# A change to a kernel

A Trainium2 kernel in raw Bass. Each change is traced through the code before it is run; then its result is given, and at the end why.

## The inputs

The reference program's inputs, by name, type and shape:

~~~text
L0_attn_x: float32 [2, 2048, 128]
L0_attn_a_param: float32 [128]
L0_attn_w_in: float32 [8, 16, 16]
L0_attn_w_a: float32 [8, 16, 16]
L0_ffn_proj: float32 [128, 16]
L0_ffn_C1: float32 [16, 64]
L0_ffn_Win1: float32 [129, 64]
L0_ffn_Wout1: float32 [512, 64]
L0_ffn_C2: float32 [16, 64]
L0_ffn_Win2: float32 [513, 64]
L0_ffn_Wout2: float32 [128, 64]
L1_attn_in_proj_weight: float32 [384, 128]
L1_attn_in_proj_bias: float32 [384]
L1_attn_out_w: float32 [128, 128]
L1_attn_out_b: float32 [128]
L1_ffn_sim_matrix: float32 [128, 16]
L1_ffn_gates: float32 [16]
L1_ffn_q_proj: float32 [16, 128, 64]
L1_ffn_k_proj: float32 [16, 128, 64]
L1_ffn_v_proj: float32 [16, 128, 64]
L1_ffn_o_proj: float32 [16, 64, 128]
~~~

## The kernel

This version passes the check below. Parts that the changes do not touch are left out, as marked.

~~~python
from contextlib import ExitStack, contextmanager
import numpy as np
import concourse.bass as bass
from concourse import mybir
STAGES = 6
B, T, D = 2, 2048, 128
P = 128
TILES = B * T // P
ROW_TILES = T // P
CT = 4
CHUNK = CT * P
CHUNKS = TILES // CT
E, R, O = 16, 64, 512
# ... lines 14 to 18 left out
HD = 64
QKV = 3 * HD
ACT_GROUPS = (0, 2, 5)
DVE_GROUPS = tuple(g for g in range(E // 2) if g not in ACT_GROUPS)
ACC = 2 * len(DVE_GROUPS)
PROD = 2 * len(ACT_GROUPS)
# ... lines 25 to 28 left out
UNITS = [(i, k, min(k + 8, i + 1)) for i in range(ROW_TILES) for k in range(0, i + 1, 8)]
PAIRS = ROW_TILES // 2
TURNS = [(a, g) for a in range(PAIRS) for g in range(a + 1)]
KIND = ("ffn", "lru", "ffn", "moe", "mha", "moe")
REP = (0, 0, 1, 0, 0, 1)
# ... lines 34 to 40 left out
def after(c):
    return c + (1 + HEAD)
def free(c):
    return c + (1 + HEAD - 2)
def counted(s):
    return REP[s] * CHUNKS, REP[s] * TILES
def last_unit(i):
    return max(u for u, unit in enumerate(UNITS) if unit[0] == i)
def schedule():
    order = []
    for a in range(PAIRS + 1):
        mine = [m for m, turn in enumerate(TURNS) if turn[0] == a - 1]
        rest = [("fold", a - 2)] if a >= 2 else []
        rest += [("turn", m) for m in mine[:2]]
        for n, m in enumerate(mine):
            rest += [("turn", t) for t in mine[n + 2:n + 3]] + [("mix", m)]
        half = len(rest) // 2
        for i, part in ((2 * a, rest[:half]), (2 * a + 1, rest[half:])):
            order += [("scores", u) for u, unit in enumerate(UNITS) if unit[0] == i] + part
    return order + [("fold", PAIRS - 1)]
ORDER = schedule()
EXP_DELAY = 2
SLOTS = [event for event in ORDER if event[0] in ("turn", "fold")]
# ... lines 64 to 69 left out
def turn_tiles(m):
    return 3 if TURNS[m][0] == TURNS[m][1] else 4
# ... lines 72 to 87 left out
def program(nc, x_in, out, w):
    ctx = ExitStack()
    with ctx:
# ... lines 91 to 93 left out
        def sem(name, stage=None):
            name = name if stage is None else f"{KIND[stage]}_{name}"
            if name not in sems:
                sems[name] = ctx.enter_context(nc.semaphore(name))
            return sems[name]
        X = sb("X", [P, TILES, D])
# ... lines 100 to 120 left out
        stats = sb("stats", [P, TILES, 6])
        mean = sb("mean", [P, TILES])
        rstd = sb("rstd", [P, TILES])
        var = sb("var", [P, TILES])
        st_a = sb("st_a", [P, TILES])
        st_b = sb("st_b", [P, TILES])
        inv_norm = sb("inv_norm", [P, TILES])
        xn = sb("xn", [P, 2, CT, D])
        gate = sb("gate", [P, TILES, E])
# ... lines 130 to 145 left out
        lg = room_sb("lg", [P, TILES, E])
        srt = room_sb("srt", [P, TILES, E])
        e1 = room_sb("e1", [P, TILES, E])
        e2 = room_sb("e2", [P, TILES, E])
        e3 = room_sb("e3", [P, TILES, E])
        e4 = room_sb("e4", [P, TILES, E])
# ... lines 152 to 185 left out
        qkv = sb("qkv", [P, TILES, QKV])
# ... lines 187 to 189 left out
        v_s = sb("v_s", [P, ROW_TILES, 2 * HD], F32R)
# ... lines 191 to 198 left out
        row_sum = sb("row_sum", [P, ROW_TILES, 2])
        inv_sum = sb("inv_sum", [P, ROW_TILES])
# ... lines 201 to 211 left out
        def over_e(a):
            return a.unsqueeze(2).broadcast_to([P, a.shape[1], E])
# ... lines 214 to 235 left out
        def _(pool):
# ... lines 237 to 245 left out
            for s in (3,):
                for name in ("qkv_done", "rw_ready"):
                    pool.sem_inc(sem(name, s), HEAD)
            def normalised(s, c, par):
                C0 = counted(s)[0]
                pool.wait_ge(sem("xt_done", s), free(C0 + c))
                nc.gpsimd.tensor_tensor(xn[:, par], X[:, bass.ds(CT * c, CT), :],
                                        mean[:, bass.ds(CT * c, CT)].unsqueeze(2).broadcast_to([P, CT, D]),
                                        ALU.subtract).then_inc(sem("xn_mid", s), 1)
                pool.wait_ge(sem("xn_mid", s), after(C0 + c))
                nc.gpsimd.tensor_tensor(xn[:, par], xn[:, par],
                                        rstd[:, bass.ds(CT * c, CT)].unsqueeze(2).broadcast_to([P, CT, D]),
# ... lines 258 to 263 left out
            def ffn(s):
                C0, N0 = counted(s)
# ... lines 266 to 274 left out
                with pool.Fori(0, CHUNKS // 2) as i:
                    for par in range(2):
                        c = 2 * i + par
                        pool.wait_ge(sem("at_done", s), free(C0 + c))
                        for at in (0, 2 * E):
                            last = nc.gpsimd.tensor_copy(a_s[:, par, :, at:at + E], gate[:, bass.ds(CT * c, CT), :])
# ... lines 281 to 285 left out
            def experts(s):
                C0, N0 = counted(s)
# ... lines 288 to 291 left out
                own.did(nc.gpsimd.memset(row_sum[:, :, :], 0.0))
                own.settle()
                def gather(c, par, t):
                    n, q = CT * c + t, t % 2
                    pool.wait_ge(sem("prod_done", s), PROD * CT * c + (PROD * (N0 + t) + 2 * PROD))
                    own.did(nc.gpsimd.tensor_tensor(prod[:, q, 2:4, :], prod[:, q, 2:4, :], prod[:, q, 4:6, :], ALU.add))
                    own.settle()
                    pool.wait_ge(sem("acc_done", s), ACC * CT * c + (ACC * (N0 + t) + 2 * ACC))
                    own.did(nc.gpsimd.tensor_tensor(prod[:, q, 2:4, :], prod[:, q, 2:4, :], acc[:, q, :, :], ALU.add))
                    own.settle()
                    nc.gpsimd.tensor_tensor(qkv[:, bass.ds(n, 1), :].rearrange("p o d -> p (o d)"), prod[:, q, 2, :], prod[:, q, 3, :],
                                            ALU.add).then_inc(sem("qkv_done", s), 1)
# ... lines 304 to 314 left out
                with pool.Fori(0, B) as b:
                    pool.wait_ge(sem("rw_scaled", s), REP[s] * B + b + 1)
                    for k in range(per_row):
                        c, par = per_row * b + k, k % 2
                        pool.wait_ge(sem("rwt_done", s), free(C0 + c))
                        for at in (0, 2 * E):
                            last = nc.gpsimd.tensor_copy(rw_s[:, par, :, at:at + E], gate[:, bass.ds(CT * c, CT), :])
                        last.then_inc(sem("rw_ready", s), 1)
            def heads(s):
                C0, N0 = counted(s)
# ... lines 325 to 328 left out
                def normalised_pair(j, par):
                    pool.wait_ge(sem("xt_done", s), free(C0 + j))
                    part = X_rows[:, :, bass.ds(j, 1), :].rearrange("p b o d -> p b (o d)")
                    nc.gpsimd.tensor_tensor(xn[:, par, 0:2, :], part, mean_r[:, :, bass.ds(j, 1)].broadcast_to([P, B, D]),
                                            ALU.subtract).then_inc(sem("xn_mid", s), 1)
                    pool.wait_ge(sem("xn_mid", s), after(C0 + j))
                    nc.gpsimd.tensor_tensor(xn[:, par, 0:2, :], xn[:, par, 0:2, :], rstd_r[:, :, bass.ds(j, 1)].broadcast_to([P, B, D]),
                                            ALU.mult).then_inc(sem("xn_ready", s), 1)
                    nc.gpsimd.tensor_tensor(part, part, wt["b_out"][:, :].unsqueeze(1).broadcast_to([P, B, D]),
                                            ALU.add).then_inc(sem("x_biased", s), 1)
                def second_value(j, par):
                    pool.wait_ge(sem("hv_ready", s), after(C0 + j))
                    value = hq[:, par, 1, 2 * D:3 * D].rearrange("p (h d) -> p h d", h=HEADS).unsqueeze(1)
                    nc.gpsimd.tensor_tensor(hp[:, 1].rearrange("p t (h d) -> p t h d", h=HEADS),
                                            value.broadcast_to([P, 2, HEADS, D // HEADS]),
                                            hw[:, par, 1].unsqueeze(3).broadcast_to([P, 2, HEADS, D // HEADS]),
# ... lines 345 to 349 left out
                with pool.Fori(0, ROW_TILES // 2 - 2) as i:
# ... lines 351 to 353 left out
                for j in range(ROW_TILES - 3, ROW_TILES):
# ... lines 355 to 359 left out
        def _(pe):
# ... lines 361 to 393 left out
            def ffn(s):
                C0, N0 = counted(s)
# ... lines 396 to 429 left out
                def hidden(c, j):
                    for m, part in enumerate((wo1_h, wo1_l)):
                        last = nc.tensor.matmul(bank(j)[:, :], part[:, j * P:(j + 1) * P], z1_r[:, bass.ds(CHUNK * c, CHUNK)],
# ... lines 433 to 467 left out
            def recurrence(s):
                C0, N0 = counted(s)
# ... lines 470 to 483 left out
            def experts(s):
                C0, N0 = counted(s)
# ... lines 486 to 495 left out
                def bank_left(c, t, g):
                    other = g - RING if g >= RING else g + RING
                    mine, name, per = (ACT_GROUPS, "prod_done", PROD) if other in ACT_GROUPS else (DVE_GROUPS, "acc_done", ACC)
                    this_tile = per if g >= RING else 0
                    pe.wait_ge(sem(name, s), per * CT * c + (per * (N0 + t) + this_tile + 2 * (mine.index(other) + 1)))
# ... lines 501 to 528 left out
                with pe.Fori(0, B) as b:
                    U0, M0, A0 = (REP[s] * B + b) * len(UNITS), (REP[s] * B + b) * len(TURNS), (REP[s] * B + b) * PAIRS
# ... lines 531 to 542 left out
                    def scores(u):
                        i, k0, k1 = UNITS[u]
                        pe.wait_ge(sem("exp_done", s), free(U0 + u))
# ... lines 546 to 555 left out
                    def slot_left(event):
                        kind, n = slot_before(event)
                        if kind == "turn":
                            pe.wait_ge(sem("pt_lo", s), after(M0 + n))
                        if kind == "fold":
                            pe.wait_ge(sem("at_copied", s), after(A0 + n))
                    def turn(m):
                        a, g = TURNS[m]
                        if g == 0:
                            pe.wait_ge(sem("exp_done", s), after(U0 + last_unit(2 * a + 1)))
                        slot_left(("turn", m))
                        at = 0
                        for k in (2 * g, 2 * g + 1):
                            for i in (2 * a, 2 * a + 1):
                                if k <= i:
                                    last = nc.tensor.transpose(bank(slot_bank(("turn", m)))[:, at:at + P], prob[:, i % 4, k * P:(k + 1) * P], ident[:, :])
                                    at += P
                        last.then_inc(sem("pt_done", s), 1)
                    def mix(m):
                        a, g = TURNS[m]
                        pe.wait_ge(sem("pt_lo", s), after(M0 + m))
                        if m == 0:
                            pe.wait_ge(sem("v_lo", s), REP[s] * B + b + 1)
                        if g == 0:
                            pe.wait_ge(sem("ot_copied", s), free(A0 + a + 1))
                        at = 0
                        for k in (2 * g, 2 * g + 1):
                            n = 2 * P if k <= 2 * a else P
                            for m2, part in enumerate(pt[m % 3]):
                                last = nc.tensor.matmul(bank(6)[:, 2 * P - n:2 * P], v_s[:, k, :], part[:, at:at + n],
                                                        start=(k == 0 and m2 == 0), stop=(k == 2 * a + 1 and m2 == 1))
                            at += n
                        if g == a:
                            last.then_inc(sem("ot_done", s), 1)
                    def fold(a):
                        pe.wait_ge(sem("ot_copied", s), after(A0 + a))
# ... lines 592 to 600 stand in the diff
                        pe.wait_ge(sem("rwt_lo", s), free(C0 + c))
                        carry_wait(pe)
                        for t in range(CT):
                            last = nc.tensor.transpose(bank(par)[0:4 * E, t * P:(t + 1) * P], rw_s[:, par, t, :], ident[:, :])
                        last.then_inc(sem("rwt_done", s), 1)
                    def spread(k, g):
                        n = (E // 2) * (C0 + per_row * b)
                        if g == 0:
                            pe.wait_ge(sem("rwt_lo", s), after(C0 + per_row * b + k))
# ... lines 610 to 623 stand in the diff
                            elif k + 1 < per_row:
                                spread(k + 1, g + 2 - E // 2)
                            if g == 1 and k + 1 < per_row:
                                weights(k + 1)
                            pe.wait_ge(sem("mx_done", s), n + ((E // 2) * (k + 1) + g + 1))
                            for t in range(CT):
                                last = nc.tensor.matmul(bank(6 + par)[:, t * D:(t + 1) * D], mx_s[:, g % RING, t * P:(t + 1) * P],
                                                        wt["wo"][:, g, :], start=(g == 0 and t == 0), stop=(g == E // 2 - 1 and t == CT - 1),
                                                        skip_group_check=True)
                            last.then_inc(sem("og_done", s), 1)
            def heads(s):
                C0, N0 = counted(s)
                def to_xt(j, par):
                    pe.wait_ge(sem("xn_ready", s), after(C0 + j))
                    pe.wait_ge(sem("xt_copied", s), free(C0 + j + 1))
                    for t in range(2):
                        last = nc.tensor.transpose(bank(0)[:, t * P:(t + 1) * P], xn[:, par, t, :], ident[:, :])
                    last.then_inc(sem("xt_done", s), 1)
                def project(j, par):
                    pe.wait_ge(sem("xt_copied", s), after(C0 + j))
                    pe.wait_ge(sem("hq_copied", s), free(C0 + j))
                    for t in range(2):
                        nc.tensor.matmul(bank(2 + 2 * par + t)[:, 0:3 * D], xt[:, par, t * P:(t + 1) * P], wt["w_qkv"][:, :],
                                         start=True, stop=False)
                        last = nc.tensor.matmul(bank(2 + 2 * par + t)[:, 0:3 * D], h_one[:, :], hb[:, :], start=False, stop=True)
                    last.then_inc(sem("hq_done", s), 1)
                def attended(j, par):
                    pe.wait_ge(sem("ho_ready", s), after(C0 + j))
                    pe.wait_ge(sem("ot_copied", s), free(C0 + j + 1))
# ... lines 653 to 671 left out
                with pe.Fori(0, ROW_TILES // 2 - 2) as i:
# ... lines 673 to 678 left out
                for j in range(ROW_TILES - 3, ROW_TILES):
                    if j + 2 < ROW_TILES:
# ... lines 681 to 683 left out
                output(ROW_TILES - 1, 1)
# ... lines 685 to 692 left out
        def _(act):
            for s in (0,):
                for name in ("xt_copied", "u_copied", "at_copied", "g2_copied"):
# ... lines 696 to 698 left out
            for s in (3,):
                for name in ("xt_copied", "ge_done", "qt_hi", "kt_hi", "exp_done", "pt_hi", "ot_copied", "at_copied", "rwt_hi"):
# ... lines 701 to 718 left out
            def norm(s):
                C0, N0 = counted(s)
# ... lines 721 to 731 left out
            def ffn(s):
                C0, N0 = counted(s)
                norm(s)
                to_xt = copy_xt(s, "u_done")
                def first(c, par, ahead=True):
# ... lines 737 to 739 left out
                    nc.scalar.activation(big_a[:, bass.ds(CHUNK * c, CHUNK)], bank(4 + par)[:, :], ACT.Identity,
# ... lines 741 to 751 left out
                def high_weights(c, par):
                    act.wait_ge(sem("at_done", s), after(C0 + c))
                    act.wait_ge(sem("g_done", s), free(C0 + c))
                    nc.scalar.activation(at_r[:, par, :], bank(par)[0:4 * E, :], ACT.Copy).then_inc(sem("at_copied", s), 1)
                def second(c, par, ahead):
# ... lines 757 to 759 left out
                    nc.scalar.activation(big_b[:, bass.ds(CHUNK * c, CHUNK)], bank(4 + par)[:, :], ACT.Copy).then_inc(sem("g2_copied", s), 1)
# ... lines 761 to 771 left out
            def recurrence(s):
                C0, N0 = counted(s)
                norm(s)
                act.preload_act_table(ACT.Exp)
                def gates(c, par):
                    tok = bass.ds(CHUNK * c, CHUNK)
# ... lines 778 to 790 left out
                def roots(c, par):
                    tok = bass.ds(CHUNK * c, CHUNK)
                    nc.scalar.activation(big_b[:, tok], big_b[:, tok], ACT.Sqrt, scale=-1.0, bias=one_col).then_inc(sem("m_done", s), 1)
                pair_loop(CHUNKS // 2, roots)
            def experts(s):
                C0, N0 = counted(s)
# ... lines 797 to 799 left out
                    act.wait_ge(sem("gd_ready", s), after(C0 + c))
                    nc.scalar.activation(ge[:, par], ge[:, par], ACT.Exp).then_inc(sem("ge_done", s), 1)
                def copy(c, par):
                    act.wait_ge(sem("xt_done", s), after(C0 + c))
                    act.wait_ge(sem("y_done", s), YC * c + YC * (C0 + 1))
                    nc.scalar.activation(xt_h[:, par, :], bank(par)[:, :], ACT.Copy).then_inc(sem("xt_copied", s), 1)
                def products(c, par, t):
                    act.wait_ge(sem("qkv_done", s), CT * c + free(N0 + t))
                    for m, g in enumerate(ACT_GROUPS):
                        act.wait_ge(sem("y_done", s), YC * c + ((E // 2) * (N0 + t) + g + 1 + 2 * YC))
                        for h in range(2):
                            e = 2 * g + h
                            nc.scalar.activation(prod[:, t % 2, 2 * m + h, :], bank(4 + g % RING)[:, h * QKV:(h + 1) * QKV], ACT.Copy,
                                                 scale=gate_s[:, par, t, e:e + 1]).then_inc(sem("prod_done", s), 1)
                def main(c, par, ahead):
                    if ahead:
                        copy(c + 1, 1 - par)
                    act.wait_ge(sem("rw_done", s), after(C0 + c))
                    for t in range(CT):
                        products(c, par, t)
                        if ahead and t == 2:
                            expo(c + 1, 1 - par)
                copy(0, 0)
                expo(0, 0)
                with act.Fori(0, CHUNKS // 2 - 1) as i:
                    for par in range(2):
                        main(2 * i + par, par, True)
                main(CHUNKS - 2, 0, True)
                main(CHUNKS - 1, 1, False)
# ... lines 829 to 835 stand in the diff
                        act.wait_ge(sem("qkt_done", s), after(C0 + c))
                        nc.scalar.activation(q_t[:, k * CHUNK:(k + 1) * CHUNK], bank(par)[:, :], ACT.Copy).then_inc(sem("qt_hi", s), 1)
                        nc.scalar.activation(k_h[:, k * CHUNK:(k + 1) * CHUNK], bank(2 + par)[:, :], ACT.Copy).then_inc(sem("kt_hi", s), 1)
                    def probabilities(u):
                        i, k0, k1 = UNITS[u]
                        if k0 == 0:
                            act.wait_ge(sem("max_ready", s), after(N0 + ROW_TILES * b + i))
                        nc.scalar.activation(prob[:, i % 4, k0 * P:k1 * P], bank(2 * (u % 2), 2)[:, 0:(k1 - k0) * P], ACT.Exp,
                                             scale=HD ** -0.5, bias=neg_max[:, i % 4:i % 4 + 1],
                                             accum_out=row_sum[:, i, k0 // 8:k0 // 8 + 1]).then_inc(sem("exp_done", s), 1)
                    def high_part(m):
                        act.wait_ge(sem("pt_done", s), after(M0 + m))
                        width = P * turn_tiles(m)
                        nc.scalar.activation(pt[m % 3][0][:, 0:width], bank(slot_bank(("turn", m)))[:, 0:width], ACT.Copy).then_inc(sem("pt_hi", s), 1)
                    def halves(a):
                        act.wait_ge(sem("ot_done", s), after(A0 + a))
                        act.wait_ge(sem("at_done", s), free(A0 + a))
                        nc.scalar.activation(o_s[:, a % 2, :], bank(6)[:, 0:2 * P], ACT.Copy).then_inc(sem("ot_copied", s), 1)
                    def attention(a):
                        act.wait_ge(sem("at_done", s), after(A0 + a))
# ... lines 856 to 862 stand in the diff
                                    probabilities(u)
                                due, turns = [], 0
                            due.append(n)
                        if kind == "turn":
                            if TURNS[n][1] == 0 and last_unit(2 * TURNS[n][0] + 1) in due:
                                for u in due:
                                    probabilities(u)
                                due = []
                            high_part(n)
                            turns += 1
                            if turns >= EXP_DELAY and due:
                                probabilities(due.pop(0))
                        if kind == "fold":
                            attention(n)
# ... lines 877 to 882 stand in the diff
                        nc.scalar.activation(rw_t[:, par, :], bank(par)[0:4 * E, :], ACT.Copy).then_inc(sem("rwt_hi", s), 1)
            def heads(s):
                C0, N0 = counted(s)
                norm(s)
                act.preload_act_table(ACT.Exp)
                def to_xt(j, par):
                    act.wait_ge(sem("xt_done", s), after(C0 + j))
                    act.wait_ge(sem("hq_done", s), free(C0 + j))
                    nc.scalar.activation(xt[:, par, 0:2 * P], bank(0)[:, 0:2 * P], ACT.Copy).then_inc(sem("xt_copied", s), 1)
                def copy_qkv(j, par):
                    act.wait_ge(sem("hq_done", s), after(C0 + j))
                    act.wait_ge(sem("ho_ready", s), free(C0 + j))
                    nc.scalar.activation(hq[:, par], bank(2 + 2 * par, 2).rearrange("p (t e) -> p t e", t=2)[:, :, 0:3 * D], ACT.Copy).then_inc(sem("hq_copied", s), 1)
                def weights(j, par):
                    act.wait_ge(sem("hd_ready", s), after(C0 + j))
                    nc.scalar.activation(hw[:, par], hw[:, par], ACT.Exp).then_inc(sem("hw_done", s), 1)
                def copy_attended(j, par):
                    act.wait_ge(sem("ot_done", s), after(C0 + j))
                    act.wait_ge(sem("out_done", s), free(C0 + j))
                    nc.scalar.activation(ot_s[:, par], bank(1)[:, 0:2 * P].rearrange("p (t d) -> p t d", t=2), ACT.Copy).then_inc(sem("ot_copied", s), 1)
                to_xt(0, 0)
                to_xt(1, 1)
                copy_qkv(0, 0)
                to_xt(2, 0)
                copy_qkv(1, 1)
                weights(0, 0)
                to_xt(3, 1)
                weights(1, 1)
                copy_qkv(2, 0)
                copy_attended(0, 0)
                with act.Fori(0, ROW_TILES // 2 - 2) as i:
# ... lines 914 to 919 left out
                for j in range(ROW_TILES - 3, ROW_TILES):
                    if j + 1 < ROW_TILES:
                        weights(j + 1, 1 - j % 2)
                    if j + 2 < ROW_TILES:
# ... lines 924 to 929 left out
        def _(dve):
# ... lines 931 to 944 left out
            def then(instruction):
                own.did(instruction)
                own.settle()
# ... lines 948 to 951 left out
            def setup():
# ... lines 953 to 957 left out
                then(v.scalar_tensor_tensor(sp_t[:, 3:4], a[:, :], 0.0, sp_t[:, 2:3], ALU.max, ALU.add))
# ... lines 959 to 961 left out
                own.did(v.tensor_scalar(sgate[:, :], sim_t[:, 1, :], 0.5, 0.5, ALU.mult, ALU.add))
# ... lines 963 to 965 left out
                then(v.reciprocal(sim_t[:, 0, :], sim_t[:, 0, :]))
# ... lines 967 to 978 left out
            def norm(s):
                C0, N0 = counted(s)
                own.settle()
                m_even, m_odd = stats[:, :, 1], stats[:, :, 4]
                own.did(v.tensor_tensor(mean[:, :], m_even, m_odd, ALU.add))
                own.did(v.tensor_tensor(st_a[:, :], m_even, m_odd, ALU.subtract))
                then(v.tensor_tensor(st_b[:, :], stats[:, :, 2], stats[:, :, 5], ALU.add))
                own.did(v.tensor_scalar(mean[:, :], mean[:, :], 0.5, None, ALU.mult))
                then(v.scalar_tensor_tensor(st_a[:, :], st_a[:, :], 0.25, st_a[:, :], ALU.mult, ALU.mult))
                then(v.scalar_tensor_tensor(st_a[:, :], st_b[:, :], 1.0 / D, st_a[:, :], ALU.mult, ALU.add))
                if s in (3, 5):
                    own.did(v.tensor_scalar(st_b[:, :], st_a[:, :], float(D), None, ALU.mult))
                v.tensor_scalar(var[:, :], st_a[:, :], LN_EPS, None, ALU.add).then_inc(sem("var_ready", s), 1)
                dve.wait_ge(sem("sd_ready", s), REP[s] + 1)
                v.reciprocal(rstd[:, :], var[:, :]).then_inc(sem("norm_ready", s), 1)
                if s in (3, 5):
# ... lines 995 to 997 left out
                    then(v.reciprocal(inv_norm[:, :], st_b[:, :]))
            def add_to_x(s, c, par, source, scale, tiles=CT):
                C0 = counted(s)[0]
                part = X[:, bass.ds(tiles * c, tiles), :].rearrange("p t d -> p (t d)")
                v.scalar_tensor_tensor(part, source, scale, part, ALU.mult, ALU.add).then_inc(sem("x_added", s), 1)
                dve.wait_ge(sem("x_added", s), after(C0 + c))
                for t in range(tiles):
                    own.did(v.bn_stats(stats[:, bass.ds(tiles * c + t, 1), :].rearrange("p o k -> p (o k)"),
                                       X[:, bass.ds(tiles * c + t, 1), :].rearrange("p o d -> p (o d)")))
            def ffn(s):
                C0, N0 = counted(s)
# ... lines 1009 to 1011 left out
                def sort(c, par):
                    some = slice(0, CT * E)
                    dve.wait_ge(sem("lg_done", s), after(C0 + c))
                    own.did(v.tensor_copy(lg[:, bass.ds(CT * c, CT), :], bank(2 + par)[:, some].rearrange("p (t e) -> p t e", t=CT)))
# ... lines 1016 to 1027 left out
                    own.did(v.tensor_copy(srt[:, bass.ds(CT * c, CT), :], srt_s[:, par]))
# ... lines 1029 to 1031 left out
                ks = k_row[:, :].unsqueeze(1).broadcast_to([P, TILES, E])
                iks = inv_k[:, :].unsqueeze(1).broadcast_to([P, TILES, E])
# ... lines 1034 to 1039 left out
                v.tensor_scalar(st_a[:, :], st_a[:, :], 1.0 / E, LN_EPS, ALU.mult, ALU.add).then_inc(sem("lv_ready", s), 1)
                dve.wait_ge(sem("ls_ready", s), REP[s] + 1)
                then(v.reciprocal(st_a[:, :], st_a[:, :]))
# ... lines 1043 to 1049 left out
                own.did(v.tensor_tensor_scan(e1[:, :, :].rearrange(flat), seg[:, :], srt[:, :, :].rearrange(flat), 0.0, ALU.mult, ALU.add))
                then(v.tensor_tensor(e2[:, :, :], srt[:, :, :], srt[:, :, :], ALU.mult))
                own.did(v.tensor_tensor(e1[:, :, :], e1[:, :, :], iks, ALU.mult))
                then(v.tensor_tensor_scan(e3[:, :, :].rearrange(flat), seg[:, :], e2[:, :, :].rearrange(flat), 0.0, ALU.mult, ALU.add))
# ... lines 1054 to 1057 left out
                then(v.tensor_scalar(e4[:, :, :], e4[:, :, :], -1.0, 1.0, ALU.mult, ALU.add))
# ... lines 1059 to 1069 left out
                v.tensor_tensor(gate[:, :, :], lg[:, :, :], lg[:, :, :], ALU.mult).then_inc(sem("entmax_done", s), 1)
                def first(c, par):
                    tok = bass.ds(CHUNK * c, CHUNK)
# ... lines 1073 to 1077 left out
                def low_weights(c, par):
                    dve.wait_ge(sem("at_copied", s), after(C0 + c))
# ... lines 1080 to 1096 left out
                def second(c, par):
                    dve.wait_ge(sem("z2_done", s), after(C0 + c))
                    dve.wait_ge(sem("out_done", s), free(C0 + c))
                    v.scalar_tensor_tensor(z2_s[:, par, :], bank(4 + par)[:, :], wt["b2"][:, :],
                                           big_b[:, bass.ds(CHUNK * c, CHUNK)], ALU.add, ALU.mult).then_inc(sem("z2_ready", s), 1)
                def add(c, par):
                    dve.wait_ge(sem("out_done", s), after(C0 + c))
                    add_to_x(s, c, par, bank(6 + par), 0.5)
                def chunk(c, par, behind):
                    for j in range(OC):
                        high_part(c + 1, j)
                        if behind and j == 1:
                            add(c - 1, 1 - par)
# ... lines 1110 to 1116 left out
                add(CHUNKS - 2, 0)
                second(CHUNKS - 1, 1)
                add(CHUNKS - 1, 1)
            def recurrence(s):
                C0, N0 = counted(s)
# ... lines 1122 to 1127 left out
                def gated(c, par):
                    dve.wait_ge(sem("tx_done", s), after(C0 + c))
                    dve.wait_ge(sem("xt_copied", s), after(C0 + c))
                    v.scalar_tensor_tensor(big_c[:, bass.ds(CHUNK * c, CHUNK)], tx_s[:, par, :], 1.0, xt[:, par, :],
                                           ALU.add, ALU.mult).then_inc(sem("bx_done", s), 1)
# ... lines 1133 to 1142 left out
                with own.loop(0, B, per_row * (1 + CT)) as b:
                    def recur(k):
                        c, par = per_row * b + k, k % 2
                        tok = bass.ds(CHUNK * c, CHUNK)
# ... lines 1147 to 1150 left out
                        v.tensor_tensor_scan(y_s[:, par, :], big_a[:, tok], big_c[:, tok],
                                             0.0 if k == 0 else y_s[:, 1 - par, CHUNK - 1:CHUNK],
                                             ALU.mult, ALU.add).then_inc(sem("y_ready", s), 1)
                    def add(k):
                        dve.wait_ge(sem("yt_done", s), after(C0 + per_row * b + k))
                        add_to_x(s, per_row * b + k, k % 2, bank(6 + k % 2), 1.0)
                    for k in range(per_row):
                        recur(k)
                        if k:
                            add(k - 1)
                    add(per_row - 1)
            def experts(s):
                C0, N0 = counted(s)
# ... lines 1164 to 1166 left out
                def route(c, par, step):
                    t1, t2 = m8[:, par, :, 0], m8[:, par, :, 1]
                    own.settle()
                    if step == 0:
                        dve.wait_ge(sem("lg_done", s), after(C0 + c))
                        v.tensor_tensor(gl[:, :, :], bank(2 + par)[:, some].rearrange("p (t e) -> p t e", t=CT),
                                        inv_norm[:, bass.ds(CT * c, CT)].unsqueeze(2).broadcast_to([P, CT, E]),
                                        ALU.mult).then_inc(sem("lg_copied", s), 1)
                    elif step == 1:
                        dve.wait_ge(sem("lg_copied", s), after(C0 + c))
                        own.did(v.tensor_tensor(gl[:, :, :], gl[:, :, :], sgate[:, :].unsqueeze(1).broadcast_to([P, CT, E]), ALU.subtract))
# ... lines 1178 to 1187 left out
                    elif step == 4:
                        v.tensor_tensor(ge[:, par], g1[:, :, :], over_e(gc[:, 0, :]), ALU.subtract).then_inc(sem("gd_ready", s), 1)
                        own.did(v.tensor_scalar(gc[:, 1, :], gc[:, 1, :], 1.0, None, ALU.add))
                        own.did(v.tensor_tensor(g2[:, :, :], gl[:, :, :], over_e(t2), ALU.is_gt))
                        own.did(v.tensor_tensor_scan(g4[:, :, :].rearrange(flat), seg[:, some], g3[:, :, :].rearrange(flat), 0.0, ALU.mult, ALU.add))
# ... lines 1193 to 1196 left out
                    elif step == 7:
                        own.did(v.tensor_tensor(g3[:, :, :], g3[:, :, :], g2[:, :, :], ALU.add))
                    elif step == 8:
                        own.did(v.tensor_tensor(g3[:, :, :], g3[:, :, :], over_e(gc[:, 2, :]), ALU.mult))
                    elif step == 9:
                        own.did(v.scalar_tensor_tensor(g3[:, :, :], gl[:, :, :], 0.0, g3[:, :, :], ALU.is_gt, ALU.add))
# ... lines 1203 to 1207 left out
                    elif step == 12:
                        own.did(v.reciprocal(gc[:, 3, :], gc[:, 3, :]))
                    elif step == 13:
                        v.tensor_tensor(gate_s[:, par], g3[:, :, :], over_e(gc[:, 3, :]), ALU.mult).then_inc(sem("rw_done", s), 1)
                    elif step == 14:
                        dve.wait_ge(sem("rw_done", s), after(C0 + c))
                        own.did(v.tensor_copy(gate[:, bass.ds(CT * c, CT), :], gate_s[:, par]))
                ROUTE_STEPS = 15
                ROUTE = 1 + CT + 5 + 3 + 5 + 3 + 1
                def combine(c, par, t, between=None):
                    q = t % 2
                    dve.wait_ge(sem("qkv_done", s), CT * c + free(N0 + t))
                    for m, g in enumerate(DVE_GROUPS):
                        dve.wait_ge(sem("y_done", s), YC * c + ((E // 2) * (N0 + t) + g + 1 + 2 * YC))
                        for h in range(2):
# ... lines 1223 to 1225 left out
                            if m == 0:
                                dve.wait_ge(sem("prod_done", s), PROD * CT * c + (PROD * (N0 + t) + PROD + h + 1))
                                last = v.scalar_tensor_tensor(acc[:, q, h, :], y, weight, prod[:, q, h, :], ALU.mult, ALU.add)
                            else:
                                dve.wait_ge(sem("acc_done", s), ACC * CT * c + (ACC * (N0 + t) + ACC + 2 * m - 1 + h))
                                last = v.scalar_tensor_tensor(acc[:, q, h, :], y, weight, acc[:, q, h, :], ALU.mult, ALU.add)
# ... lines 1232 to 1244 left out
                                for step in range(ROUTE_STEPS):
                                    if step * (CT - 1) * groups // ROUTE_STEPS == (t - 1) * groups + m:
                                        route(c + 1, 1 - par, step)
                        combine(c, par, t, between if ahead else None)
                dve.wait_ge(sem("sim_ready"), 1)
                low_part(0, 0)
                for step in range(ROUTE_STEPS):
                    route(0, 0, step)
                with own.loop(0, CHUNKS // 2 - 1, 2 * ROUTE) as i:
                    for par in range(2):
                        main(2 * i + par, par, True)
                main(CHUNKS - 2, 0, True)
                main(CHUNKS - 1, 1, False)
                per_row = T // CHUNK
                with own.loop(0, B, len(UNITS) + 2 + CHUNKS // 2 * CT) as b:
                    M0 = (REP[s] * B + b) * len(TURNS)
                    U0 = (REP[s] * B + b) * len(UNITS)
                    def twice(k):
                        c, par = per_row * b + k, k % 2
                        dve.wait_ge(sem("qkt_done", s), free(C0 + c))
                        for copy in range(2):
                            last = v.tensor_copy(qk_s[:, par, :, :, copy, :],
                                                 qkv[:, bass.ds(CT * c, CT), 0:2 * HD].rearrange("p t (m d) -> p t m d", m=2))
                        last.then_inc(sem("qk_ready", s), 1)
                    def low_parts(k):
                        c, par = per_row * b + k, k % 2
                        cols = slice(k * CHUNK, (k + 1) * CHUNK)
                        dve.wait_ge(sem("qt_hi", s), after(C0 + c))
# ... lines 1273 to 1279 stand in the diff
                    v.tensor_tensor(v_s[:, :, HD:2 * HD], qkv[:, bass.ds(ROW_TILES * b, ROW_TILES), 2 * HD:QKV], v_s[:, :, 0:HD].bitcast(F32),
                                    ALU.subtract).then_inc(sem("v_lo", s), 1)
                    for k in range(per_row):
                        low_parts(k)
                        if k + 2 < per_row:
                            twice(k + 2)
                    def unit_maximum(u):
                        dve.wait_ge(sem("s_done", s), after(U0 + u))
                        i, k0, k1 = UNITS[u]
                        own.did(v.tensor_reduce(row_max[:, u % 4:u % 4 + 1], bank(2 * (u % 2), 2)[:, 0:(k1 - k0) * P], AX.X, ALU.max))
                        if u == last_unit(i):
                            own.settle()
                            neg = neg_max[:, i % 4:i % 4 + 1]
                            maxima = [row_max[:, w % 4:w % 4 + 1] for w, unit in enumerate(UNITS) if unit[0] == i]
                            if len(maxima) == 1:
                                last = v.tensor_scalar(neg, maxima[0], -(HD ** -0.5), None, ALU.mult)
                            else:
                                last = v.tensor_scalar(neg, maxima[0], maxima[1], -(HD ** -0.5), ALU.max, ALU.mult)
                            last.then_inc(sem("max_ready", s), 1)
                    def low_turn(m):
                        width = P * turn_tiles(m)
# ... lines 1301 to 1316 stand in the diff
                        v.tensor_tensor(rw_t[2 * E:4 * E, par, :], bank(par)[2 * E:4 * E, :], rw_t[2 * E:4 * E, par, :].bitcast(F32),
                                        ALU.subtract).then_inc(sem("rwt_lo", s), 1)
                    def add(k):
                        dve.wait_ge(sem("og_done", s), (E // 2) * (C0 + per_row * b) + (E // 2) * (k + 2))
                        add_to_x(s, per_row * b + k, k % 2, bank(6 + k % 2), 0.5)
                    weights(0)
                    dve.wait_ge(sem("at_copied", s), after((REP[s] * B + b) * PAIRS + PAIRS - 1))
                    for k in range(per_row):
                        n = (E // 2) * (C0 + per_row * b)
                        for g in range(E // 2):
                            dve.wait_ge(sem("bc_done", s), n + ((E // 2) * (k + 1) + g + 1))
                            dve.wait_ge(sem("og_done", s), n + ((E // 2) * (k + 1) + g + 1 - RING))
                            v.tensor_tensor(mx_s[:, g % RING, :], bank(2 + g % RING)[:, :], att_t[:, k * CHUNK:(k + 1) * CHUNK],
                                            ALU.mult).then_inc(sem("mx_done", s), 1)
                            if g == 2 and k:
                                add(k - 1)
                            if g == 4 and k + 1 < per_row:
                                weights(k + 1)
                    add(per_row - 1)
            def heads(s):
                C0, N0 = counted(s)
                own.did(v.tensor_copy(hb[:, :], wt["b_qkv"]))
                own.did(v.tensor_copy(h_one[:, :], wt["fold"][:, 0:1].broadcast_to([P, P])))
                own.settle()
                v.tensor_tensor(hb[HD:P, :], wt["b_qkv"][HD:P, :], hb[HD:P, :].bitcast(F32), ALU.subtract).then_inc(sem("hb_ready"), 1)
                norm(s)
                scaling = (D // HEADS) ** -0.5
                hd = D // HEADS
                def steps(j, par, ahead=True, here=True, behind=True):
                    q, k = hq[:, 1 - par, :, 0:D], hq[:, 1 - par, :, D:2 * D]
                    value = hq[:, par, 0, 2 * D:3 * D].rearrange("p (h d) -> p h d", h=HEADS).unsqueeze(1)
# ... lines 1348 to 1350 left out
                    if here:
                        dve.wait_ge(sem("hw_done", s), after(C0 + j))
                        v.tensor_tensor(hr[:, 1], hw[:, par, 0], hw[:, par, 1], ALU.add).then_inc(sem("hw_steps"), 1)
                    if ahead:
                        own.settle()
                        own.did(v.tensor_tensor(hp[:, 2:4].rearrange("p a t d -> p (a t) d")[:, 1:3, :], q,
                                                hp[:, 2, 0, :].unsqueeze(1).broadcast_to([P, 2, D]), ALU.mult))
                    if here:
                        dve.wait_ge(sem("hw_steps"), 3 * j + 1)
                        v.reciprocal(hr[:, 1], hr[:, 1]).then_inc(sem("hw_steps"), 1)
# ... lines 1361 to 1363 left out
                    if here:
                        dve.wait_ge(sem("hw_steps"), 3 * j + 2)
                        v.tensor_tensor(hw[:, par], hw[:, par], hr[:, 1].unsqueeze(1).broadcast_to([P, 2, 2, HEADS]), ALU.mult).then_inc(sem("hv_ready", s), 1)
# ... lines 1367 to 1370 left out
                    if here:
                        dve.wait_ge(sem("hv_ready", s), after(C0 + j))
                        v.tensor_tensor(hp[:, 0].rearrange("p t (h d) -> p t h d", h=HEADS), value.broadcast_to([P, 2, HEADS, hd]),
                                        hw[:, par, 0].unsqueeze(3).broadcast_to([P, 2, HEADS, hd]), ALU.mult).then_inc(sem("hw_steps"), 1)
                    if behind:
                        put_out(j - 1, 1 - par)
                    if here:
# ... lines 1378 to 1380 left out
                        v.tensor_tensor(ho[:, par], hp[:, 0], hp[:, 1], ALU.add).then_inc(sem("ho_ready", s), 1)
                def put_out(j, par):
                    dve.wait_ge(sem("out_done", s), after(C0 + j))
                    dve.wait_ge(sem("x_biased", s), after(C0 + j))
                    part = X_rows[:, :, bass.ds(j, 1), :].rearrange("p b o d -> p b (o d)")
                    v.tensor_tensor(part, bank(6 + par)[:, 0:2 * D].rearrange("p (t d) -> p t d", t=2), part,
                                    ALU.add).then_inc(sem("x_added", s), 1)
                    dve.wait_ge(sem("x_added", s), after(C0 + j))
                    for r in range(B):
                        own.did(v.bn_stats(stats[:, bass.ds(ROW_TILES * r + j, 1), :].rearrange("p o k -> p (o k)"),
                                           X[:, bass.ds(ROW_TILES * r + j, 1), :].rearrange("p o d -> p (o d)")))
                steps(-1, 1, here=False, behind=False)
                steps(0, 0, behind=False)
                with own.loop(0, ROW_TILES // 2 - 1, 2 * (4 + B)) as i:
                    for n in (1, 2):
                        steps(2 * i + n, n % 2)
                steps(ROW_TILES - 1, 1, ahead=False)
                put_out(ROW_TILES - 1, 1)
            setup()
            for n in range(TILES):
                if n % ROW_TILES == 0:
                    dve.wait_ge(sem(f"x_loaded_{n // ROW_TILES}"), 16)
# ... lines 1403 to 1412 left out
_SHAPES = {
    "early": {
        "ident": (0, P, P), "ones": (0, P, P), "causal": (0, P, P), "k_row": (0, P, E), "inv_k": (0, P, E), "seg": (0, P, TILES * E),
# ... lines 1416 to 1418 left out
    "late": {
        "wo": (0, P, E * HD), "w_qkv": (0, P, 3 * D), "b_qkv": (0, P, 3 * D), "w_out": (0, P, D), "b_out": (0, P, D), "fold": (0, P, P)},
# ... lines 1421 to 1431 left out
def laid_out(i):
    k = np.arange(1, E + 1, dtype=np.float32)
    seg = np.ones((TILES, E), np.float32)
# ... lines 1435 to 1442 left out
    parts = {
# ... lines 1444 to 1446 left out
        "fold": np.tile(np.eye(HD, dtype=np.float32), (2, 2)),
        "k_row": np.broadcast_to(k, (P, E)),
        "inv_k": np.broadcast_to(1 / k, (P, E)),
        "seg": np.broadcast_to(seg.reshape(1, -1), (P, TILES * E)),
# ... lines 1451 to 1460 left out
        "gates": np.broadcast_to(i["L1_ffn_gates"], (P, E)),
# ... lines 1462 to 1464 left out
        "b_qkv": np.broadcast_to(i["L1_attn_in_proj_bias"], (P, 3 * D)),
        "w_out": i["L1_attn_out_w"].T,
        "b_out": np.broadcast_to(i["L1_attn_out_b"], (P, D)),
# ... lines 1468 to 1477 left out
def kernel(**inputs):
# ... lines 1479 to 1484 left out
    aps = {n: nc.dram_tensor(n, a.shape, F32, kind="ExternalInput").ap() for n, a in arrays.items()}
    out = nc.dram_tensor("out_dram", (B, T, D), F32, kind="ExternalOutput").ap()
# ... lines 1487 to 1489 left out
~~~

## The check

Each version is built for the chip and then run in the instruction-level simulator with its race detector on. The run must end, and the outputs must be finite and agree with the reference within bounds. A version can fail by a data race, a semaphore race, a deadlock, NaN or inf, wrong values, a read of memory that it has not written, or a refusal by the build. The simulator fills memory that was never written with NaN and refuses most reads of bytes that still belong to an earlier tile.

## Change 1, to the kernel above

~~~diff
--- before.py
+++ after.py
@@ -592,9 +592,6 @@
                         slot_left(("fold", a))
                         nc.tensor.matmul(bank(slot_bank(("fold", a)))[:, 0:2 * P], wt["fold"], o_s[:, a % 2, :],
                                          start=True, stop=True).then_inc(sem("at_done", s), 1)
-                    for kind, n in ORDER:
-                        {"scores": scores, "turn": turn, "mix": mix, "fold": fold}[kind](n)
-                    pe.wait_ge(sem("at_copied", s), after(A0 + PAIRS - 1))
                     def weights(k):
                         c, par = per_row * b + k, k % 2
                         pe.wait_ge(sem("rw_ready", s), after(C0 + c))
@@ -610,14 +607,17 @@
                         pe.wait_ge(sem("mx_done", s), n + ((E // 2) * (k + 1) + g + 1 - RING))
                         nc.tensor.matmul(bank(2 + g % RING)[:, :], pick[:, g, :], rw_t[:, k % 2, :], start=True, stop=True)\
                             .then_inc(sem("bc_done", s), 1)
+                    for kind, n in ORDER[:-1]:
+                        {"scores": scores, "turn": turn, "mix": mix, "fold": fold}[kind](n)
                     weights(0)
+                    spread(0, 0)
+                    spread(0, 1)
+                    fold(PAIRS - 1)
+                    pe.wait_ge(sem("at_copied", s), after(A0 + PAIRS - 1))
                     for k in range(per_row):
                         c, par = per_row * b + k, k % 2
                         n = (E // 2) * (C0 + per_row * b)
                         pe.wait_ge(sem("x_added", s), free(C0 + c))
-                        if k == 0:
-                            spread(k, 0)
-                            spread(k, 1)
                         for g in range(E // 2):
                             if g < E // 2 - 2:
                                 spread(k, g + 2)
@@ -829,7 +829,7 @@
                 per_row = T // CHUNK
                 with act.Fori(0, B) as b:
                     U0, M0, A0 = (REP[s] * B + b) * len(UNITS), (REP[s] * B + b) * len(TURNS), (REP[s] * B + b) * PAIRS
-                    act.wait_ge(sem("qkv_done", s), after(N0 + TILES - 1))
+                    act.wait_ge(sem("qkv_done", s), ROW_TILES * b + after(N0 + ROW_TILES - 1))
                     nc.scalar.activation(v_s[:, :, 0:HD], qkv[:, bass.ds(ROW_TILES * b, ROW_TILES), 2 * HD:QKV], ACT.Copy).then_inc(sem("v_hi", s), 1)
                     for k in range(per_row):
                         c, par = per_row * b + k, k % 2
@@ -856,7 +856,7 @@
                         nc.scalar.activation(att_t[:, a * 2 * P:(a + 1) * 2 * P], bank(slot_bank(("fold", a)))[:, 0:2 * P], ACT.Copy)\
                             .then_inc(sem("at_copied", s), 1)
                     due, turns = [], 0
-                    for kind, n in ORDER:
+                    for kind, n in ORDER[:-1]:
                         if kind == "scores":
                             if UNITS[n][1] == 0:
                                 for u in due:
@@ -877,6 +877,8 @@
                         if kind == "mix" and TURNS[n][0] == TURNS[n][1]:
                             halves(TURNS[n][0])
                     for k in range(per_row):
+                        if k == 1:
+                            attention(PAIRS - 1)
                         c, par = per_row * b + k, k % 2
                         act.wait_ge(sem("rwt_done", s), after(C0 + c))
                         act.wait_ge(sem("bc_done", s), (E // 2) * (C0 + per_row * b) + (E // 2) * max(k, 1))
@@ -1273,7 +1275,7 @@
                         v.tensor_tensor(q_t[HD:P, cols], bank(par)[HD:P, :], q_t[HD:P, cols].bitcast(F32), ALU.subtract).then_inc(sem("qt_lo", s), 1)
                         dve.wait_ge(sem("kt_hi", s), after(C0 + c))
                         v.tensor_tensor(k_l[:, cols], bank(2 + par)[:, :], k_h[:, cols].bitcast(F32), ALU.subtract).then_inc(sem("kt_lo", s), 1)
-                    dve.wait_ge(sem("qkv_done", s), after(N0 + TILES - 1))
+                    dve.wait_ge(sem("qkv_done", s), ROW_TILES * b + after(N0 + ROW_TILES - 1))
                     twice(0)
                     twice(1)
                     dve.wait_ge(sem("v_hi", s), REP[s] * B + b + 1)
@@ -1301,16 +1303,19 @@
                         dve.wait_ge(sem("pt_hi", s), after(M0 + m))
                         v.tensor_tensor(pt[m % 3][1][:, 0:width], bank(slot_bank(("turn", m)))[:, 0:width], pt[m % 3][0][:, 0:width].bitcast(F32),
                                         ALU.subtract).then_inc(sem("pt_lo", s), 1)
+                    def scale_weights():
+                        dve.wait_ge(sem("exp_done", s), after(U0 + len(UNITS) - 1))
+                        then(v.tensor_tensor(inv_sum[:, :], row_sum[:, :, 0], row_sum[:, :, 1], ALU.add))
+                        then(v.reciprocal(inv_sum[:, :], inv_sum[:, :]))
+                        mine = gate[:, bass.ds(ROW_TILES * b, ROW_TILES), :]
+                        v.tensor_tensor(mine, mine, inv_sum[:, :].unsqueeze(2).broadcast_to([P, ROW_TILES, E]), ALU.mult).then_inc(sem("rw_scaled", s), 1)
                     for kind, n in ORDER:
                         if kind == "scores":
                             unit_maximum(n)
                         if kind == "turn":
                             low_turn(n)
-                    dve.wait_ge(sem("exp_done", s), after(U0 + len(UNITS) - 1))
-                    then(v.tensor_tensor(inv_sum[:, :], row_sum[:, :, 0], row_sum[:, :, 1], ALU.add))
-                    then(v.reciprocal(inv_sum[:, :], inv_sum[:, :]))
-                    mine = gate[:, bass.ds(ROW_TILES * b, ROW_TILES), :]
-                    v.tensor_tensor(mine, mine, inv_sum[:, :].unsqueeze(2).broadcast_to([P, ROW_TILES, E]), ALU.mult).then_inc(sem("rw_scaled", s), 1)
+                            if TURNS[n] == (PAIRS - 1, 3):
+                                scale_weights()
                     def weights(k):
                         c, par = per_row * b + k, k % 2
                         dve.wait_ge(sem("rwt_hi", s), after(C0 + c))
~~~

### Trace

1. Hunks, in diff order.
 - PE: the `ORDER` loop and the `at_copied` wait move below the definitions of `weights` and `spread`.
 - PE: `ORDER[:-1]` runs, then `weights(0)`, `spread(0, 0)`, `spread(0, 1)`, `fold(PAIRS - 1)`, the `at_copied` wait, and the chunk loop without its `k == 0` spreads. Touched: bank 0, banks 2 and 3, the last fold's slot bank, `rw_s`, `rw_t`, `o_s`.
 - ACT: the `qkv_done` threshold becomes per row.
 - ACT: `ORDER[:-1]`, with `attention(PAIRS - 1)` issued at `k == 1` of the `rw_t` loop. Touched: `att_t`, `at_copied`.
 - DVE: the same `qkv_done` threshold.
 - DVE: the scaling of `gate` becomes `scale_weights()`, called after `low_turn` of turn (7, 3). Touched: `row_sum`, `inv_sum`, `gate`, `rw_scaled`.

2. Constants. `TILES` = 32, `ROW_TILES` = 16, `PAIRS` = 8, `per_row` = 4, `CHUNKS` = 8. The pool adds `HEAD` to `qkv_done` at the start, and `after(c)` = c + 1 + HEAD. `len(TURNS)` = 36, so (7, 3) is turn 31. The last entry of `ORDER` is `("fold", 7)`, appended by `schedule`, so `ORDER[:-1]` drops exactly that event.

3. Does the PE order make a cycle? For b = 0 the PE ends its mixes, then `weights(0)` waits for `rw_ready`. The pool raises it after `rw_scaled`, which the DVE raises after turn (7, 3). `spread(0, 0)` waits for `rwt_lo`, which DVE `weights(0)` raises after `rwt_hi`, which ACT raises at k = 0, before the new `attention` call. ACT at k = 0 needs `rwt_done`, raised by PE `weights(0)`, and the `bc_done` threshold 8·(chunks before the row) + 8, unchanged. Then `fold(7)` raises `at_done`; ACT at k = 1 runs `attention(7)` before its wait on the second `rwt_done`; `at_copied` frees PE and DVE. PE `weights(1)`, at g = 1, comes after that. Had `attention` stood below the k = 1 wait there would be a cycle; the line `if k == 1: attention(PAIRS - 1)` stands above it. The chain is acyclic, and b = 1 only shifts every threshold.

4. Can `scale_weights` wait for ever on `exp_done`? The DVE waits for all units after `low_turn(31)`. On ACT, turn (7, 0) meets `last_unit(15) in due`, if that unit is still due, and flushes all of `due` before `high_part`. The scores of pair 7 stand in the a = 7 pass and the turns of pair 7 in the a = 8 pass, so the last unit is issued before `high_part` of turn (7, 0), either already in the a = 7 pass or by that flush. `low_turn(31)` already waited for `pt_hi` of turn 31, later on ACT than every exponential. The wait is therefore satisfied from ACT's side alone.

5. Does `scale_weights` read complete data? `row_sum` is accumulated by `probabilities`, each raising `exp_done`; the wait covers all of them. For rows with one unit the second column is zeroed by the pool's `memset` with `own.settle()`. Both steps into `inv_sum` use `then`, which settles before the next read; the Trainium skill warns that a Vector read after write needs a semaphore, and these have one. The two `own` counts per trip remain two, so `len(UNITS) + 2 + ...` still matches. In the next row, ACT overwrites `row_sum` only after a `max_ready` raised later by the DVE.

6. Does anything still need the old `gate` or `rw_s`? `gate` rows of b are read by the pool under `rw_scaled` = `REP[s] * B + b + 1`, still one increment per row. The pool may now fill `rw_s` for k = 0 and 1 while later transposes read `prob`. The fill is held for old chunks by `rwt_done`, `free(C0 + c)`. Whether `rw_s` shares bytes with `prob` stands in left-out lines.

7. PSUM: can `weights(0)` and the early spreads hit banks in use? Scores use `bank(2 * (u % 2), 2)`, banks 0 to 3. Their readers are `unit_maximum` and `probabilities`; the DVE passes the last `exp_done` before `rw_scaled`, and PE waits for `rw_ready` behind it. So bank 0 is free. Banks 2 and 3 are written after `rwt_lo`, later still. The mix bank is 6, untouched by the spreads. The fold's slot bank formula is left out, but `fold` keeps `slot_left(("fold", a))`.

8. Was the `x_added` wait, formerly ahead of the early spreads, protecting them? `x_added` follows the DVE's read of `bank(6 + k % 2)`, which the output matmuls overwrite; spreads write `bank(2 + g % RING)` under `mx_done`. The output matmuls still follow `x_added`. Nothing is lost.

9. Does DVE reach `att_t` too early? The first `mx_s` product stands after `dve.wait_ge(sem("at_copied", s), after(... PAIRS - 1))`, which counts `attention(7)`. `at_copied` also remains before PE's `spread(0, 2)`. The slot bank is thus drained before reuse. `o_s` for pair 7 is filled by `halves(7)`, issued with the last mix and hence before ACT's k loop; `fold` waits for `ot_copied`.

10. Thresholds on `qkv_done`. For REP 0, b = 0: 16 + HEAD, so tiles 0 to 15 are finished; b = 1: 16 + 16 + HEAD, all 32, the old value. For the second expert stage N0 = 32 shifts both. The pool alone increments after the initial count, one per tile. `v_s` reads `bass.ds(ROW_TILES * b, ROW_TILES)`, and `twice(k)` reads chunks 4b + k, at most 4b + 3: all inside row b.

11. What else did the old, larger wait cover? At b = 0 the pool may still be gathering tiles 30 and 31: `prod` read and written, `acc` read, `qkv` tiles 30 and 31 written. The attention of b = 0 reads `qkv` tiles 0 to 15 only, disjoint. `prod` and `acc` are not named in attention. The expert banks 4 to 7 are read by ACT and DVE, not by the pool; the first turn's transposes follow `exp_done`, issued on ACT behind its products and behind `max_ready`, issued on DVE behind its combines. The Trainium skill calls these queues strict FIFO. Whether `qk_s` or `q_t` shares bytes with `prod` or `acc` is again in left-out lines.

12. Operand legality: every moved instruction keeps its operands, engine and memory. No allocation grows.

13. Weighing. No printed line gives a cycle, a wrong count or a stale read. The riskiest new access is attention for row 0 running beside the last gathers; on `qkv` it is closed by `ROW_TILES * b + after(N0 + ROW_TILES - 1)` with row-limited reads. What remains is sharing of bytes in unseen allocations, either `prod`/`acc` with attention buffers or `rw_s` with `prob`, which would be a data race. A pass is the forecast.

Verdict before the run: it passes the check (chance of passing: 77 in 100).

### Result

The version passed the check.

## Why change 1 passed

A near version deadlocked:

~~~text
DeadlockException: Deadlock detected!
simulate(): machine quiescent with 7 timeline(s) still parked — deadlock:
  Core 0: PE waits for DVE, DVE waits for ACT, ACT waits for PE.
  The program has branches, so an instruction said to be still to come may never run.
  Core 0: PE is stuck at I-13019 (FusedRegOps, just before kernel.py:608): moe_rwt_lo (Sem192) is 2 and must be >= 3. DVE I-10406 (TensorTensor, kernel.py:1320) would add 1, but DVE is stuck at it; 7 more instructions would add to it.
[cut]
~~~

From that version to this one:

~~~diff
--- before.py
+++ after.py
@@ -857,5 +857,5 @@
                             .then_inc(sem("at_copied", s), 1)
                     due, turns = [], 0
-                    for kind, n in ORDER:
+                    for kind, n in ORDER[:-1]:
                         if kind == "scores":
                             if UNITS[n][1] == 0:
@@ -878,4 +878,6 @@
                             halves(TURNS[n][0])
                     for k in range(per_row):
+                        if k == 1:
+                            attention(PAIRS - 1)
                         c, par = per_row * b + k, k % 2
                         act.wait_ge(sem("rwt_done", s), after(C0 + c))
~~~

The change could most easily have broken in the order across three queues. PE now issues `weights(0)`, `spread(0, 0)` and `spread(0, 1)` before `fold(PAIRS - 1)`. `spread(0, 0)` waits for `rwt_lo`, which DVE raises after `rwt_hi`. ACT raises `rwt_hi` in its `for k in range(per_row)` loop. So ACT must copy chunk 0 into `rw_t` before it waits for the last fold's `at_done`. `ORDER[:-1]` on ACT, with `if k == 1:` above `attention(PAIRS - 1)`, gives that order. It also keeps `attention` ahead of the second `rwt_done` wait, whose transposes PE issues only after `at_copied`.

The near version kept `for kind, n in ORDER:` on ACT, so `attention(7)` came before the k loop. The message shows PE stuck with `moe_rwt_lo` at 2, needing 3. DVE is stuck at I-10406, which would add 1, and likely waits for `rwt_hi`. ACT waits for PE, likely for the last fold's `at_done`. PE waits for DVE, DVE for ACT and ACT for PE, so the circle closes.

The deciding rule comes from the code and the message: each queue stops at an unmet wait, so no wait may stand ahead of an increment on which its own release depends.

The trace in hindsight. Step 3 decided it: it followed PE, DVE and ACT round the new order and named the line that opens the circle, which the near version's run confirms. The message's needed value of 3 fits `after(0)` with `HEAD` equal to 2, a value the trace left symbolic. Steps 6 and 11 left open whether `rw_s` shares bytes with `prob`, and `prod` or `acc` with attention buffers; step 7 left open the fold's slot bank. Those rested on left-out lines. The pass shows that none of these fails in the simulator's check; it settles nothing about the chip.

To carry over. When one engine's work is moved ahead of an event that another engine waits for, walk each queue in issue order and check that the increment the moved work needs is not behind a wait for that later event.
